# A change to a kernel

A Trainium2 kernel in raw Bass. Each change is traced through the code before it is run; then its result is given, and at the end why.

## The inputs

From the reference program:

~~~python
kernel_name = 'mk_adj_resnorm_d2_adj_r2_981c21'
_drawn_inputs = setup_inputs
def setup_inputs(seed: int=0):
    np.random.seed(seed)
    _w = jnp.asarray
    def _rec_inputs():
        import jax
        import jax.numpy as jnp
        _gk = jax.random.key(seed)
        x = -0.0002928 + 1 * jax.random.normal(jax.random.fold_in(_gk, 1), (4096, 256), jnp.float32)
        _a = jax.random.bernoulli(jax.random.fold_in(_gk, 2), 0.00195312, (4096, 4096))
        _a = jnp.logical_or(_a, jnp.eye(4096, dtype=bool))
        _af = _a.astype(jnp.float32)
        _af = _af * jax.random.uniform(jax.random.fold_in(_gk, 3), (4096, 4096), jnp.float32, 0.05, 1)
        adj = _af
        return (x, adj)
    x, adj = _rec_inputs()
    def _L0_gnn_setup():
        import jax, jax.numpy as jnp
        import numpy as np
        N_NODES = 4096
        DIM = 256
        key = jax.random.key(seed)
        k1, k2, k3, k4 = jax.random.split(key, 4)
        x = jax.random.normal(k1, (N_NODES, DIM), dtype=jnp.float32)
        adj = jax.random.uniform(k2, (N_NODES, N_NODES), dtype=jnp.float32)
        bound = 1.0 / np.sqrt(DIM)
        W = jax.random.uniform(k3, (DIM, DIM), minval=-bound, maxval=bound, dtype=jnp.float32)
        b = jax.random.uniform(k4, (DIM,), minval=-bound, maxval=bound, dtype=jnp.float32)
        return {'x': x, 'adj': adj, 'W': W, 'b': b}
    _L0_gnn_all = _L0_gnn_setup()
    _L0_gnn_in = {k: v for k, v in _L0_gnn_all.items() if k in ('W', 'b')}
    del _L0_gnn_all
    def _L1_gnn_setup():
        import jax, jax.numpy as jnp
        import numpy as np
        N = 4096
        D = 256
        key = jax.random.key(seed)
        ks = jax.random.split(key, 6)
        s = 1.0 / np.sqrt(D)
        return {'x': jax.random.normal(ks[0], (N, D), jnp.float32), 'spatial_encoding': jax.random.normal(ks[1], (N, N), jnp.float32), 'edge_encoding': jax.random.normal(ks[2], (N, N), jnp.float32), 'Wq': jax.random.normal(ks[3], (D, D), jnp.float32) * s, 'bq': jnp.zeros((D,), jnp.float32), 'Wk': jax.random.normal(ks[4], (D, D), jnp.float32) * s, 'bk': jnp.zeros((D,), jnp.float32), 'Wv': jax.random.normal(ks[5], (D, D), jnp.float32) * s, 'bv': jnp.zeros((D,), jnp.float32)}
    _L1_gnn_all = _L1_gnn_setup()
    _L1_gnn_in = {k: v for k, v in _L1_gnn_all.items() if k in ('Wq', 'bq', 'Wk', 'bk', 'Wv', 'bv')}
    del _L1_gnn_all
    return {'x': x, 'adj': adj, 'L0_gnn_W': _L0_gnn_in['W'], 'L0_gnn_b': _L0_gnn_in['b'], 'L1_gnn_Wq': _L1_gnn_in['Wq'], 'L1_gnn_bq': _L1_gnn_in['bq'], 'L1_gnn_Wk': _L1_gnn_in['Wk'], 'L1_gnn_bk': _L1_gnn_in['bk'], 'L1_gnn_Wv': _L1_gnn_in['Wv'], 'L1_gnn_bv': _L1_gnn_in['bv']}
def setup_inputs(seed=0):
    import zlib
    import numpy as np
    out = dict(_drawn_inputs(seed))
    spreads = {'L1_gnn_bq': (0.0, 0.8), 'L1_gnn_bk': (0.0, 0.8), 'L1_gnn_bv': (0.0, 0.1)}
    factors = {}
    for name, (base, spread) in spreads.items():
        noise = np.random.default_rng([zlib.crc32(name.encode()), seed]).standard_normal(out[name].shape)
        drawn = base * np.exp(spread * noise) if base else spread * noise
        out[name] = jnp.asarray(drawn.astype(out[name].dtype))
    for name, factor in factors.items():
        out[name] = (out[name] * factor).astype(out[name].dtype)
    return out
~~~

## The kernel

This version passes the check below. Parts that the changes do not touch are left out, as marked.

~~~python
import concourse.bass as bass
from concourse import mybir
from contextlib import ExitStack
N, D, P = 4096, 256, 128
TILES = N // P
HALVES = D // P
BANK = 512
GROUPS = N // BANK
GT = BANK // P
# ... lines 10 to 16 stand in the diff
NEWTON_STEPS = 3
F32 = mybir.dt.float32
F32R = mybir.dt.float32r
# ... lines 20 to 22 left out
AX_X = mybir.AxisListType.X
def two_layers(nc, xT, x, adjT, adj, w0T, wqT, wkT, wvT, b0, bq, bk, bv, eye, out):
    q_dram = nc.dram_tensor("q_scratch", (TILES, P, 2, HALVES, P), F32, kind="Internal").ap()
    x1_dram = nc.dram_tensor("x1_scratch", (TILES, P, D), F32, kind="Internal").ap()
# ... lines 27 to 50 stand in the diff
        for n in shape[1:]:
            words *= n
# ... lines 53 to 65 stand in the diff
    stats = little("stats", [P, 6])
    mean_var = little("mean_var", [P, 2])
# ... lines 68 to 87 stand in the diff
        w0_ready = sem("w0_ready")
        wq_scaled = sem("wq_scaled")
        w_hi = sem("w_hi")
# ... lines 91 to 97 left out
        a_loaded = [sem(f"a_loaded{i}") for i in range(AC)]
# ... lines 99 to 101 left out
        agg_read = sem("agg_read")
        agg_biased = sem("agg_biased")
        x_loaded = [sem(f"x_loaded{i}") for i in range(2)]
        x_added = sem("x_added")
        x1_ready = sem("x1_ready")
        x1b_ready = sem("x1b_ready")
        x1_stored = [sem(f"x1_stored{i}") for i in range(2)]
        x1b_stored = [sem(f"x1b_stored{i}") for i in range(2)]
# ... lines 110 to 114 left out
        qkv_product = sem("qkv_product")
        qkv_hi = sem("qkv_hi")
# ... lines 117 to 130 stand in the diff
        sum_found = sem("sum_found")
        sum_inverted = sem("sum_inverted")
        o_half = sem("o_half")
        o_read = sem("o_read")
# ... lines 135 to 142 left out
        held = {name: sem(f"held_{name}") for name in ("vector", "gpsimd")}
        def hold(engine, name, semaphore, value):
# ... lines 145 to 153 stand in the diff
                sp.dma_start(x0_raw[:, slot], xT[2 * i + slot]).then_inc(x0_loaded[slot], 16)
            load_x0(0, 0, False)
            load_x0(0, 1, False)
            for n, w in enumerate((wqT, wkT, wvT)):
                sp.dma_start(w_raw[:, n + 1], w).then_inc(w_loaded, 16)
            sp.dma_start(b0_all[:, :], b0.partition_broadcast(P)).then_inc(const_loaded, 16)
            sp.dma_start(bv_all[:, :], bv.partition_broadcast(P)).then_inc(const_loaded, 16)
            sp.dma_start(bq_raw[:, :], bq).then_inc(const_loaded, 16)
            sp.dma_start(bk_col[:, :], bk).then_inc(const_loaded, 16)
            sp.dma_start(ident[:, :], eye).then_inc(const_loaded, 16)
            for c in range(AC):
                sp.dma_start(a_raw[:, c], adjT[0][:, c]).then_inc(a_loaded[c], 16)
# ... lines 166 to 175 left out
            with sp.Fori(1, TILES // 2) as i:
                for slot in range(2):
                    load_a(2 * i + slot)
                    sp.wait_ge(x_added, 2 * i + slot - 1)
                    sp.dma_start(resid[:, slot], x[2 * i + slot]).then_inc(x_loaded[slot], 16)
            sp.wait_ge(a_ready, AC * TILES)
            def load_group(i, slot, again):
                g = 2 * i + slot
                if again:
                    sp.wait_ge(g_transposed, HALVES * (g - 1))
                for s in range(2):
                    sp.wait_ge(x1_stored[s], 16 * GT // 2 * (g + 1))
                sp.dma_start(x1_group[:, slot], x1_dram[bass.ds(GT * g, GT)].rearrange("i p d -> p i d")
                             ).then_inc(g_loaded[slot], 16)
            load_group(0, 0, False)
            load_group(0, 1, False)
# ... lines 192 to 221 stand in the diff
                pe.matmul(bank, left(HI), right(HI), start=first, stop=False)
                pe.matmul(bank, left(HI), right(LO), start=False, stop=False)
                return pe.matmul(bank, left(LO), right(HI), start=False, stop=last)
            def project_rows(bank, slot, pair, w):
                for k in range(2):
                    rows = slice((2 * pair + k) * P, (2 * pair + k + 1) * P)
                    for h in range(HALVES):
                        done = three_passes(bank[:, k * D:(k + 1) * D],
# ... lines 230 to 234 left out
            def y_group(i, slot, again):
                g = 2 * i + slot
                pe.wait_ge(x0_split, g + 1)
                for pair in range(2):
                    bank = s_bank[2 * slot + pair]
# ... lines 240 to 248 left out
            def aggregate(t, slot, again):
                if again:
                    pe.wait_ge(agg_read, t - 1)
                for c in range(AC):
                    pe.wait_ge(a_ready, AC * t + c + 1)
                    for j in range(JA):
                        jt = c * JA + j
                        cols = slice(j * P, (j + 1) * P)
                        pe.matmul(o_bank[slot][:, :], a_split[:, slot, c, HI, cols], rhs_split[:, jt, :, :],
                                  start=(jt == 0), stop=False)
                        done = pe.matmul(o_bank[slot][:, D:2 * D], a_split[:, slot, c, LO, cols],
                                         rhs_split[:, jt, HI, :], start=False, stop=(jt == TILES - 1))
                    done.then_inc(a_used, 1)
            aggregate(0, 0, False)
            aggregate(1, 1, False)
# ... lines 264 to 273 stand in the diff
                for h in range(HALVES):
                    if again:
                        pe.wait_ge(g_split, HALVES * (g - 1) + h + 1)
                    for k in range(GT):
                        done = pe.transpose(t_bank[h][:, k * P:(k + 1) * P],
                                            x1_group[:, slot, k, h * P:(h + 1) * P], ident[:, :])
                    done.then_inc(g_transposed, 1)
            def project_columns(i, slot, which, again):
                g = 2 * i + slot
                for half in range(HALVES):
                    r = 2 * which + half
                    if again:
# ... lines 286 to 294 stand in the diff
                g = 2 * i + slot
                for pair in range(2):
# ... lines 297 to 311 stand in the diff
            qkv_group(0, 1, True, False)
            with pe.Fori(1, GROUPS // 2 - 1) as i:
                qkv_group(i, 0, True, False)
# ... lines 315 to 375 stand in the diff
                act.wait_ge(x0_loaded[slot], 16 * (i + 1))
                if again:
                    act.wait_ge(y_product, 2 * (g - 1))
                act.activation(xT_split[:, slot, HI], x0_raw[:, slot], ACT.Copy).then_inc(x0_hi, 1)
            def y_rows(i, slot):
# ... lines 381 to 387 stand in the diff
            with act.Fori(1, GROUPS // 2) as i:
                y_rows(i - 1, 0)
# ... lines 390 to 392 left out
            y_rows(GROUPS // 2 - 1, 0)
            y_rows(GROUPS // 2 - 1, 1)
            def a_tile(i, slot, again):
                t = 2 * i + slot
                for c in range(AC):
                    act.wait_ge(a_loaded[c], 16 * (t + 1))
                    if again:
                        act.wait_ge(a_used, AC * (t - 2) + c + 1)
                    act.activation(a_split[:, slot, c, HI], a_raw[:, c], ACT.Copy).then_inc(a_hi, 1)
# ... lines 402 to 404 left out
            for n in range(3):
                act.activation(w_split[:, n, HI], w_raw[:, n + 1], ACT.Copy).then_inc(w_hi, 1)
# ... lines 407 to 413 stand in the diff
                    act.wait_ge(g_transposed, HALVES * g + h + 1)
                    if again:
                        act.wait_ge(qkv_product, 6 * (g - 1))
                    act.activation(xT_split[:, slot, HI, h], t_bank[h][:, :], ACT.Copy).then_inc(g_hi, 1)
            def result_hi(i, slot, r, again):
                g = 2 * i + slot
                act.wait_ge(qkv_product, 6 * g + r + 1)
# ... lines 421 to 441 stand in the diff
            qkv_group(0, 1, False, False)
            with act.Fori(1, GROUPS // 2 - 1) as i:
                qkv_group(i, 0, True, False)
# ... lines 445 to 471 stand in the diff
                dve.bn_stats(stats[:, :], acc[:, :]).then_inc(ln_stats, 1)
                hold(dve, "vector", ln_stats, n + 1)
                dve.bn_aggr(mean_var[:, :], stats[:, :]).then_inc(ln_mean, 1)
                dve.wait_ge(ln_mean, n + 1)
                dve.tensor_scalar(var_eps[:, :], mean_var[:, 1:2], EPS, None, ALU.add).then_inc(ln_eps, 1)
# ... lines 477 to 480 left out
                dve.tensor_scalar(rstd[:, :].bitcast(I32), newton_a[:, :].bitcast(I32), -1.0,
                                  float(RSQRT_MAGIC), ALU.mult, ALU.add).then_inc(ln_seed, 1)
                dve.wait_ge(ln_seed, n + 1)
                for k in range(NEWTON_STEPS):
                    before = 3 * NEWTON_STEPS * n + 3 * k
# ... lines 486 to 489 left out
                    dve.wait_ge(ln_newton, before + 2)
                    dve.tensor_tensor(rstd[:, :], rstd[:, :], newton_a[:, :], ALU.mult).then_inc(ln_newton, 1)
                    dve.wait_ge(ln_newton, before + 3)
                return dve.tensor_scalar(write, acc[:, :], mean_var[:, 0:1], rstd[:, :], ALU.subtract, ALU.mult)
            def lo_part(out, whole, hi):
                return dve.tensor_tensor(out, whole, hi.bitcast(F32), ALU.subtract)
            dve.wait_ge(w0_hi, 1)
            lo_part(w0_split[:, LO], w_raw[:, 0], w0_split[:, HI]).then_inc(w0_ready, 1)
            def y_group(i, slot):
                dve.wait_ge(x0_hi, 2 * i + slot + 1)
                lo_part(xT_split[:, slot, LO], x0_raw[:, slot], xT_split[:, slot, HI]).then_inc(x0_split, 1)
            def y_rows(i, slot):
                for pair in range(2):
# ... lines 503 to 509 stand in the diff
            with dve.Fori(1, GROUPS // 2) as i:
                y_rows(i - 1, 0)
# ... lines 512 to 516 left out
            scale = 0.5 * D ** -0.5
            dve.wait_ge(const_loaded, 80)
            dve.tensor_scalar(bq_col[:, :], bq_raw[:, :], scale, None, ALU.mult)
            dve.tensor_scalar(w_raw[:, 1], w_raw[:, 1], scale, None, ALU.mult).then_inc(wq_scaled, 1)
# ... lines 521 to 524 left out
            def first_layer(i, slot, again):
                t = 2 * i + slot
                if again or slot == 1:
                    dve.wait_ge(x1_ready, t)
                dve.wait_ge(a_used, AC * (t + 1))
                dve.tensor_tensor(acc[:, :], o_bank[slot][:, D:2 * D], b0_all[:, :], ALU.add).then_inc(agg_biased, 1)
                dve.wait_ge(agg_biased, t + 1)
                dve.tensor_tensor(acc[:, :], o_bank[slot][:, 0:D], acc[:, :], ALU.add).then_inc(agg_read, 1)
                dve.wait_ge(agg_read, t + 1)
                dve.wait_ge(x_loaded[slot], 16 * (i + 1))
                dve.scalar_tensor_tensor(out=acc[:, :], in0=acc[:, :], scalar=0.0, in1=resid[:, slot, :],
                                         op0=ALU.max, op1=ALU.add).then_inc(x_added, 1)
                dve.wait_ge(x_added, t + 1)
                if again:
                    dve.wait_ge(x1_stored[slot], 16 * i)
                    dve.wait_ge(x1b_ready, t - 1)
                layer_norm(t, normed[:, slot, :]).then_inc(x1_ready, 1)
            a_tile(0, 0)
            a_tile(1, 1)
            for n in range(3):
                dve.wait_ge(w_hi, n + 1)
                lo_part(w_split[:, n, LO], w_raw[:, n + 1], w_split[:, n, HI]).then_inc(w_ready, 1)
            first_layer(0, 0, False)
            a_tile(2, 0)
            first_layer(0, 1, False)
            a_tile(3, 1)
            with dve.Fori(1, TILES // 2 - 1) as i:
                first_layer(i, 0, True)
                a_tile(2 * i + 2, 0)
# ... lines 554 to 561 stand in the diff
                    dve.wait_ge(g_hi, HALVES * g + h + 1)
                    lo_part(xT_split[:, slot, LO, h], t_bank[h][:, :], xT_split[:, slot, HI, h]).then_inc(g_split, 1)
            def result_lo(i, slot, r):
                g = 2 * i + slot
                dve.wait_ge(qkv_hi, 6 * g + r + 1)
# ... lines 567 to 627 stand in the diff
                if again:
                    dve.wait_ge(out_stored[slot], 16 * i)
# ... lines 630 to 655 stand in the diff
            with dve.Fori(2, TILES // 2 - 1) as i:
                step(i, 0, 3, False)
                step(i, 1, 3, False)
            step(TILES // 2 - 1, 0, 3, False)
            step(TILES // 2 - 1, 1, 3, True)
# ... lines 661 to 663 left out
        def _(pool):
# ... lines 665 to 679 left out
            with pool.Fori(0, GROUPS // 2) as i:
                for slot in range(2):
                    g = 2 * i + slot
                    hold(pool, "gpsimd", qkv_ready, 6 * g + HALVES)
                    for k in range(GT):
                        pool.dma_start(q_dram[GT * g + k].rearrange("p s h n -> p (s h) n"),
                                       q_stage[:, slot].bitcast(F32).rearrange("p s h n -> p (s h) n")[:, :, k * P:(k + 1) * P]
                                       ).then_inc(q_stored[slot], 16)
# ... lines 688 to 692 left out
            for slot in range(2):
                pool.wait_ge(out_stored[slot], 16 * TILES // 2)
def kernel(x, adj, L0_gnn_W, L0_gnn_b, L1_gnn_Wq, L1_gnn_bq, L1_gnn_Wk, L1_gnn_bk, L1_gnn_Wv, L1_gnn_bv):
# ... lines 696 to 702 stand in the diff
        return np.ascontiguousarray(np.asarray(b).reshape(HALVES, P).T)
    arrays = {
# ... lines 705 to 711 stand in the diff
        "wkT": features_first(L1_gnn_Wk),
        "wvT": features_first(L1_gnn_Wv),
        "b0": np.ascontiguousarray(L0_gnn_b),
# ... lines 715 to 717 left out
        "eye": np.eye(P, dtype=np.float32),
    }
    nc = bacc.Bacc("TRN2", target_bir_lowering=False, num_devices=1)
    args = [nc.dram_tensor(f"in_{name}", a.shape, mybir.dt.from_np(a.dtype), kind="ExternalInput").ap()
            for name, a in arrays.items()]
# ... lines 723 to 726 stand in the diff
~~~

## The check

Each version is built for the chip and then run in the instruction-level simulator with its race detector on. The run must end, and the outputs must be finite and agree with the reference within bounds. A version can fail by a data race, a semaphore race, a deadlock, NaN or inf, wrong values, a read of memory that it has not written, or a refusal by the build. The simulator fills memory that was never written with NaN and refuses most reads of bytes that still belong to an earlier tile. The race detector takes semaphore waits and drains, with what follows from them, as order. Queue order serves between TensorE's matmuls and transposes, except in the row-tile case below; on another engine it does not order a compute instruction's write after an earlier compute instruction's read, whatever the distance. It also counts as data races, when nothing orders them, two engines on one PSUM bank and 32-partition quadrant, reads included; two matmuls from different row tiles of one tiling mode into one bank and quadrant; and two Pool instructions in which different Q7 cores both read or both write the same 16 partitions, the cores being counted from each operand's start partition. A wait on an engine's compute instruction covers its earlier compute instructions. Most reads of SBUF or PSUM bytes last written under another tensor's name are refused, padding included.

## Change 1, to the kernel above

~~~diff
--- before.py
+++ after.py
@@ -10,7 +10,14 @@
 AC = 4
 ACW = N // AC
 JA = ACW // P
-SC = N // BANK
+SC = 4
+SCW = N // SC
+HC = N // BANK
+S = 32
+QUADS = P // S
+QW = N // QUADS
+PC = 4
+CT = TILES // PC
 EPS = 1e-5
 HI, LO = 0, 1
 RSQRT_MAGIC = 0x5F3759DF
@@ -27,24 +34,29 @@
     x1b_dram = nc.dram_tensor("x1_bv_scratch", (TILES, P, D), F32, kind="Internal").ap()
     base = (nc.sbuf_base + 63) // 64 * 64
     KB = 1024
-    R_RHS, R_K, R_S, R_ADJ, R_SPLIT, R_Q, R_SMALL = (base + k * KB for k in (0, 64, 128, 160, 176, 192, 196))
+    R_RHS, R_K, R_SPLIT, R_Q, R_WORK, R_SMALL = (base + k * KB for k in (0, 64, 128, 144, 148, 196))
     def at(name, shape, dt, offset):
         return nc.alloc_sbuf_tensor_at(name, shape, dt, offset=offset)
     rhs_split = at("rhs_split", [P, TILES, 2, D], F32R, R_RHS)
     a_split = at("a_split", [P, 2, AC, 2, ACW], F32R, R_K)
     k_split = at("k_split", [P, 2, HALVES, N], F32R, R_K)
-    a_raw = at("a_raw", [P, AC, ACW], F32, R_S)
-    x1_group = at("x1_group", [P, 2, GT, D], F32, R_S)
-    q_stage = at("q_stage", [P, 2, 2, HALVES, BANK], F32R, R_S + 8 * KB)
-    w_raw = at("w_raw", [P, 4, HALVES, D], F32, R_S + 24 * KB)
-    scores = at("scores", [P, 2, N], F32, R_S)
-    x0_raw = at("x0_raw", [P, 2, HALVES, BANK], F32, R_ADJ)
-    w_split = at("w_split", [P, 3, 2, HALVES, D], F32R, R_ADJ)
-    adj_ring = at("adj_ring", [P, AC, ACW], F32, R_ADJ)
     xT_split = at("xT_split", [P, 2, 2, HALVES, BANK], F32R, R_SPLIT)
     pT_split = at("pT_split", [P, 4, 2, GT, P], F32R, R_SPLIT)
     w0_split = at("w0_split", [P, 2, HALVES, D], F32R, R_Q)
     q_tile = at("q_tile", [P, 2, 2, HALVES, P], F32R, R_Q)
+    a_raw = at("a_raw", [P, AC, ACW], F32, R_WORK)
+    w_raw = at("w_raw", [P, 4, HALVES, D], F32, R_WORK + 16 * KB)
+    x0_raw = at("x0_raw", [P, 2, HALVES, BANK], F32, R_WORK + 24 * KB)
+    x1_group = at("x1_group", [P, 2, GT, D], F32, R_WORK)
+    q_stage = at("q_stage", [P, 2, 2, HALVES, BANK], F32R, R_WORK + 8 * KB)
+    w_split = at("w_split", [P, 3, 2, HALVES, D], F32R, R_WORK + 24 * KB)
+    b0_all = at("b0_all", [P, D], F32, R_WORK + 36 * KB)
+    bv_all = at("bv_all", [P, D], F32, R_WORK + 37 * KB)
+    x1b = at("x1b", [P, 2, D], F32, R_WORK + 38 * KB)
+    scores = at("scores", [P, N], F32, R_WORK)
+    dealt = at("dealt", [P, QUADS, QW], F32, R_WORK + 16 * KB)
+    pT = at("pT", [P, 2, CT, P], F32, R_WORK + 32 * KB)
+    adj_ring = at("adj_ring", [P, 2, SCW], F32, R_WORK + 40 * KB)
     small = [R_SMALL]
     def little(name, shape, dt=F32):
         words = 1
@@ -53,13 +65,10 @@
         t = at(name, shape, dt, small[0])
         small[0] += (4 * words + 31) // 32 * 32
         return t
-    b0_all = little("b0_all", [P, D])
-    bv_all = little("bv_all", [P, D])
     ident = little("ident", [P, P])
     resid = little("resid", [P, 2, D])
     acc = little("acc", [P, D])
     normed = little("normed", [P, 2, D])
-    x1b = little("x1b", [P, 2, D])
     bq_raw = little("bq_raw", [P, HALVES])
     bq_col = little("bq_col", [P, HALVES])
     bk_col = little("bk_col", [P, HALVES])
@@ -68,20 +77,22 @@
     var_eps = little("var_eps", [P, 1])
     newton_a = little("newton_a", [P, 1])
     rstd = little("rstd", [P, 1])
-    row_max8 = little("row_max8", [P, SC])
+    row_max_of = little("row_max_of", [P, SC])
     row_max = little("row_max", [P, 1])
     neg_max = little("neg_max", [P, 2, 1])
-    row_sum8 = little("row_sum8", [P, 2, SC])
+    row_sum_of = little("row_sum_of", [P, 2, SC])
     row_sum = little("row_sum", [P, 1])
-    inv_sum = little("inv_sum", [P, 1])
+    inv_sum = little("inv_sum", [P, 2, 1])
     with ExitStack() as ctx:
         def psum(name):
             return ctx.enter_context(nc.psum_tensor(name, [P, BANK], F32))
         def sem(name):
             return ctx.enter_context(nc.semaphore(name))
-        s_bank = [psum(f"s_bank{i}") for i in range(4)]
+        s_pair = [ctx.enter_context(nc.psum_tensor(f"s_pair{i}", [P, 2, BANK], F32)) for i in range(2)]
+        s_bank = [s_pair[i // 2][:, i % 2, :] for i in range(4)]
         t_bank = [psum(f"t_bank{i}") for i in range(2)]
         o_bank = [psum(f"o_bank{i}") for i in range(2)]
+        w0_loaded = sem("w0_loaded")
         w_loaded = sem("w_loaded")
         const_loaded = sem("const_loaded")
         w0_hi = sem("w0_hi")
@@ -117,14 +128,15 @@
         qkv_ready = sem("qkv_ready")
         q_stored = [sem(f"q_stored{i}") for i in range(2)]
         q_loaded = [sem(f"q_loaded{i}") for i in range(2)]
-        adj_loaded = [sem(f"adj_loaded{i}") for i in range(AC)]
+        adj_loaded = [sem(f"adj_loaded{i}") for i in range(2)]
+        p_dealt = [sem(f"p_dealt{i}") for i in range(QUADS)]
         x1b_loaded = [sem(f"x1b_loaded{i}") for i in range(2)]
         s_product = sem("s_product")
         s_ready = sem("s_ready")
         max_found = sem("max_found")
         max_ready = sem("max_ready")
         p_ready = sem("p_ready")
-        p_transposed = sem("p_transposed")
+        pT_raw = sem("pT_raw")
         pT_hi = sem("pT_hi")
         pT_ready = sem("pT_ready")
         pv_done = sem("pv_done")
@@ -145,9 +157,14 @@
             engine.wait_ge(semaphore, value)
             engine.sem_inc(held[name], 1)
         block = ctx.enter_context(nc.Block())
+        def by_quadrant(bank):
+            return bank.rearrange("p (a n) -> p a n", a=QUADS)
+        def k_nodes(i, slot, part, half):
+            return (k_split[:, part, half, :].rearrange("p (a n) -> p a n", a=QUADS)
+                    [:, :, bass.ds((2 * i + slot) * P, P)])
         @block.sync
         def _(sp):
-            sp.dma_start(w_raw[:, 0], w0T).then_inc(w_loaded, 16)
+            sp.dma_start(w_raw[:, 0], w0T).then_inc(w0_loaded, 16)
             def load_x0(i, slot, again):
                 if again:
                     sp.wait_ge(x0_split, 2 * i + slot - 1)
@@ -192,30 +209,50 @@
             with sp.Fori(1, GROUPS // 2) as i:
                 for slot in range(2):
                     load_group(i, slot, True)
-            sp.wait_ge(x_added, TILES)
-            for s in range(2):
-                sp.wait_ge(x1b_stored[s], 16 * TILES // 2)
-                sp.wait_ge(q_stored[s], 16 * GT * GROUPS // 2)
+            def load_adj(t, c):
+                sp.dma_start(adj_ring[:, c % 2], adj[t][:, bass.ds(c * SCW, SCW)]).then_inc(adj_loaded[c % 2], 16)
+            load_adj(0, 0)
+            load_adj(0, 1)
+            for slot in range(2):
+                sp.wait_ge(q_stored[slot], 16 * GT)
             for slot in range(2):
                 sp.dma_start(q_tile[:, slot].bitcast(F32), q_dram[slot]).then_inc(q_loaded[slot], 16)
-            sp.wait_ge(qkv_product, 6 * GROUPS)
-            for c in range(AC):
-                sp.dma_start(adj_ring[:, c], adj[0][:, bass.ds(c * ACW, ACW)]).then_inc(adj_loaded[c], 16)
+            sp.wait_ge(x_added, TILES)
+            for slot in range(2):
+                sp.wait_ge(x1b_stored[slot], 16 * TILES // 2)
             for slot in range(2):
                 sp.dma_start(resid[:, slot], x1b_dram[slot]).then_inc(x1b_loaded[slot], 16)
-            def load_adj(t):
-                for c in range(AC):
-                    sp.wait_ge(s_ready, SC * (t - 1) + SC // AC * (c + 1))
-                    sp.dma_start(adj_ring[:, c], adj[t][:, bass.ds(c * ACW, ACW)]).then_inc(adj_loaded[c], 16)
-            load_adj(1)
-            with sp.Fori(1, TILES // 2) as i:
-                for slot in range(2):
-                    t = 2 * i + slot
-                    sp.wait_ge(s_product, SC * (t - 1))
-                    sp.dma_start(q_tile[:, slot].bitcast(F32), q_dram[t]).then_inc(q_loaded[slot], 16)
-                    load_adj(t)
+                sp.wait_ge(q_stored[slot], 16 * GT * GROUPS // 2)
+            def feed(i, slot, before, last):
+                t = 2 * i + slot
+                for c in (2, 3):
+                    sp.wait_ge(s_ready, SC * t + c - 1)
+                    load_adj(t, c)
+                if not last:
+                    if before >= 1:
+                        sp.wait_ge(s_product, SC * t)
+                        sp.dma_start(q_tile[:, 1 - slot].bitcast(F32), q_dram[t + 1]
+                                     ).then_inc(q_loaded[1 - slot], 16)
+                    for c in (0, 1):
+                        sp.wait_ge(s_ready, SC * t + c + 3)
+                        load_adj(t + 1, c)
+                if before >= 2:
                     sp.wait_ge(o_read, t - 1)
                     sp.dma_start(resid[:, slot], x1b_dram[t]).then_inc(x1b_loaded[slot], 16)
+                for a in range(QUADS):
+                    if a == 0 and before >= 1:
+                        sp.wait_ge(pT_raw, PC * t)
+                    sp.wait_ge(p_ready, SC * t + a + 1)
+                    for q in range(QUADS):
+                        sp.dma_start(dealt[a * S:(a + 1) * S, q, :],
+                                     scores[q * S:(q + 1) * S, a * QW:(a + 1) * QW]).then_inc(p_dealt[a], 16)
+            feed(0, 0, 0, False)
+            feed(0, 1, 1, False)
+            with sp.Fori(1, TILES // 2 - 1) as i:
+                feed(i, 0, 2, False)
+                feed(i, 1, 2, False)
+            feed(TILES // 2 - 1, 0, 2, False)
+            feed(TILES // 2 - 1, 1, 2, True)
         @block.tensor
         def _(pe):
             def three_passes(bank, left, right, first, last):
@@ -264,10 +301,9 @@
             with pe.Fori(1, TILES // 2) as i:
                 aggregate(2 * i, 0, True)
                 aggregate(2 * i + 1, 1, True)
-            result_bank = s_bank + o_bank
+            result_bank = s_bank + [o[:, :] for o in o_bank]
             pe.wait_ge(const_loaded, 80)
             pe.wait_ge(w_ready, 3)
-            pe.wait_ge(agg_read, TILES)
             def transpose_group(i, slot, again):
                 g = 2 * i + slot
                 pe.wait_ge(g_loaded[slot], 16 * (i + 1))
@@ -286,9 +322,12 @@
                         pe.wait_ge(qkv_ready, 6 * (g - 1) + r + 1)
                     feats = slice(half * P, (half + 1) * P)
                     for h in range(HALVES):
-                        done = three_passes(result_bank[r][:, :],
+                        done = three_passes(result_bank[r],
                                             lambda part: w_split[:, which, part, h, feats],
-                                            lambda part: xT_split[:, slot, part, h, :],
+                                            lambda part: (
+                                                xT_split[:, slot, part, h, :] if which == 0 else
+                                                xT_split[:, slot, part, h, :].rearrange(
+                                                    "p (w a j) -> p a w j", w=GT, a=QUADS)),
                                             h == 0, h == HALVES - 1)
                     done.then_inc(qkv_product, 1)
             def project_v(i, slot, again):
@@ -297,15 +336,17 @@
                     r = 4 + pair
                     if again:
                         pe.wait_ge(qkv_ready, 6 * (g - 1) + r + 1)
+                    elif pair == 0:
+                        pe.wait_ge(agg_read, TILES)
                     project_rows(result_bank[r], slot, pair,
                                  lambda part, h: w_split[:, 2, part, h, :]).then_inc(qkv_product, 1)
             def qkv_group(i, slot, again, last):
                 g = 2 * i + slot
                 pe.wait_ge(g_split, HALVES * (g + 1))
                 project_columns(i, slot, 0, again)
-                project_columns(i, slot, 1, again)
                 if not last:
                     transpose_group(i + slot, 1 - slot, True)
+                project_columns(i, slot, 1, again)
                 project_v(i, slot, again)
             transpose_group(0, 0, False)
             qkv_group(0, 0, False, False)
@@ -315,61 +356,50 @@
                 qkv_group(i, 1, True, False)
             qkv_group(GROUPS // 2 - 1, 0, True, False)
             qkv_group(GROUPS // 2 - 1, 1, True, True)
+            def score(i, slot, again):
+                t = 2 * i + slot
+                pe.wait_ge(q_loaded[slot], 16 * (i + 1))
+                for c in range(SC):
+                    if again or c >= 2:
+                        pe.wait_ge(s_ready, SC * t + c - 1)
+                    for b in range(2):
+                        cols = slice((2 * c + b) * BANK, (2 * c + b + 1) * BANK)
+                        for h in range(HALVES):
+                            done = three_passes(s_bank[2 * (c % 2) + b],
+                                                lambda part: q_tile[:, slot, part, h, :],
+                                                lambda part: k_split[:, part, h, cols],
+                                                h == 0, h == HALVES - 1)
+                    done.then_inc(s_product, 1)
+            def attend(t, slot, again):
+                if again:
+                    pe.wait_ge(o_read, t - 1)
+                for c in range(HC):
+                    pe.wait_ge(pT_ready, HC * t + c + 1)
+                    for k in range(GT):
+                        jt = c * GT + k
+                        pe.matmul(o_bank[slot][:, :], pT_split[:, c % 4, HI, k, :], rhs_split[:, jt, :, :],
+                                  start=(jt == 0), stop=False)
+                        done = pe.matmul(o_bank[slot][:, D:2 * D], pT_split[:, c % 4, LO, k, :],
+                                         rhs_split[:, jt, HI, :], start=False, stop=(jt == TILES - 1))
+                    done.then_inc(pv_done, 1)
+            pe.wait_ge(qkv_ready, 6 * (GROUPS - 1) + 4)
+            score(0, 0, False)
+            score(0, 1, True)
             pe.wait_ge(qkv_ready, 6 * GROUPS)
-            def score(i, slot, c, again):
-                t = 2 * i + slot
-                if c == 0:
-                    pe.wait_ge(q_loaded[slot], 16 * (i + 1))
-                if again or c >= 4:
-                    pe.wait_ge(s_ready, SC * t + c - 3)
-                cols = slice(c * BANK, (c + 1) * BANK)
-                for h in range(HALVES):
-                    done = three_passes(s_bank[c % 4][:, :],
-                                        lambda part: q_tile[:, slot, part, h, :],
-                                        lambda part: k_split[:, part, h, cols],
-                                        h == 0, h == HALVES - 1)
-                done.then_inc(s_product, 1)
-            def transpose_p(t, slot, c, again):
-                pe.wait_ge(p_ready, SC * t + c + 1)
-                if again or c >= 2:
-                    pe.wait_ge(pT_ready, SC * t + c - 1)
-                for k in range(GT):
-                    lo = c * BANK + k * P
-                    done = pe.transpose(t_bank[c % 2][:, k * P:(k + 1) * P], scores[:, slot, lo:lo + P], ident[:, :])
-                done.then_inc(p_transposed, 1)
-            def attend(t, slot, c, again):
-                if c == 0 and again:
-                    pe.wait_ge(o_read, t - 1)
-                pe.wait_ge(pT_ready, SC * t + c + 1)
-                for k in range(GT):
-                    jt = c * GT + k
-                    pe.matmul(o_bank[slot][:, :], pT_split[:, c % 4, HI, k, :], rhs_split[:, jt, :, :],
-                              start=(jt == 0), stop=False)
-                    done = pe.matmul(o_bank[slot][:, D:2 * D], pT_split[:, c % 4, LO, k, :],
-                                     rhs_split[:, jt, HI, :], start=False, stop=(jt == TILES - 1))
-                done.then_inc(pv_done, 1)
-            def step(i, slot, before, last):
-                t = 2 * i + slot
-                ahead = (i + slot, 1 - slot)
-                for c in range(SC + 2):
-                    if c < SC and not last:
-                        score(*ahead, c, True)
-                    if 1 <= c <= SC:
-                        transpose_p(t, slot, c - 1, before >= 1)
-                    if c >= 2:
-                        attend(t, slot, c - 2, before >= 2)
-            for c in range(SC):
-                score(0, 0, c, False)
-            step(0, 0, 0, False)
-            step(0, 1, 1, False)
+            attend(0, 0, False)
+            score(1, 0, True)
+            attend(1, 1, False)
             with pe.Fori(1, TILES // 2 - 1) as i:
-                step(i, 0, 2, False)
-                step(i, 1, 2, False)
-            step(TILES // 2 - 1, 0, 2, False)
-            step(TILES // 2 - 1, 1, 2, True)
+                score(i, 1, True)
+                attend(2 * i, 0, True)
+                score(i + 1, 0, True)
+                attend(2 * i + 1, 1, True)
+            score(TILES // 2 - 1, 1, True)
+            attend(TILES - 2, 0, True)
+            attend(TILES - 1, 1, True)
         @block.scalar
         def _(act):
-            act.wait_ge(w_loaded, 64)
+            act.wait_ge(w0_loaded, 16)
             act.activation(w0_split[:, HI], w_raw[:, 0], ACT.Copy).then_inc(w0_hi, 1)
             def y_group(i, slot, again):
                 g = 2 * i + slot
@@ -381,7 +411,7 @@
                 for pair in range(2):
                     act.wait_ge(y_product, 2 * (2 * i + slot) + pair + 1)
                     act.activation(rhs_split[:, bass.ds(GT * (2 * i + slot) + 2 * pair, 2), HI, :],
-                                   s_bank[2 * slot + pair][:, :].rearrange("p (k d) -> p k d", k=2),
+                                   s_bank[2 * slot + pair].rearrange("p (k d) -> p k d", k=2),
                                    ACT.Copy).then_inc(y_hi, 1)
             y_group(0, 0, False)
             y_group(0, 1, False)
@@ -407,7 +437,7 @@
             with act.Fori(1, TILES // 2) as i:
                 a_tile(i, 0, True)
                 a_tile(i, 1, True)
-            result_bank = s_bank + o_bank
+            result_bank = s_bank + [o[:, :] for o in o_bank]
             def group_hi(i, slot, again):
                 g = 2 * i + slot
                 for h in range(HALVES):
@@ -421,21 +451,21 @@
                 if r < 2:
                     if again:
                         act.wait_ge(q_stored[slot], 16 * GT * i)
-                    act.activation(q_stage[:, slot, HI, r], result_bank[r][:, :], ACT.Identity,
+                    act.activation(q_stage[:, slot, HI, r], result_bank[r], ACT.Identity,
                                    bias=bq_col[:, r:r + 1]).then_inc(qkv_hi, 1)
                 elif r < 4:
-                    act.activation(k_split[:, HI, r - 2, bass.ds(g * BANK, BANK)], result_bank[r][:, :],
-                                   ACT.Identity, bias=bk_col[:, r - 2:r - 1]).then_inc(qkv_hi, 1)
+                    act.activation(k_nodes(i, slot, HI, r - 2), by_quadrant(result_bank[r]), ACT.Identity,
+                                   bias=bk_col[:, r - 2:r - 1]).then_inc(qkv_hi, 1)
                 else:
                     act.activation(rhs_split[:, bass.ds(GT * g + 2 * (r - 4), 2), HI, :],
-                                   result_bank[r][:, :].rearrange("p (k d) -> p k d", k=2),
+                                   result_bank[r].rearrange("p (k d) -> p k d", k=2),
                                    ACT.Copy).then_inc(qkv_hi, 1)
             def qkv_group(i, slot, again, last):
-                for r in range(4):
+                for r in range(2):
                     result_hi(i, slot, r, again)
                 if not last:
                     group_hi(i + slot, 1 - slot, again or slot == 1)
-                for r in (4, 5):
+                for r in range(2, 6):
                     result_hi(i, slot, r, again)
             group_hi(0, 0, False)
             qkv_group(0, 0, False, False)
@@ -445,27 +475,34 @@
                 qkv_group(i, 1, True, False)
             qkv_group(GROUPS // 2 - 1, 0, True, False)
             qkv_group(GROUPS // 2 - 1, 1, True, True)
-            def step(i, slot, first):
-                t = 2 * i + slot
-                for c in range(SC + 1):
-                    if c < SC:
-                        if c == 0:
-                            act.wait_ge(max_ready, t + 1)
-                        s = scores[:, slot, c * BANK:(c + 1) * BANK]
-                        act.activation(s, s, ACT.Exp, bias=neg_max[:, slot, :], scale=2.0,
-                                       accum_out=row_sum8[:, slot, c:c + 1]).then_inc(p_ready, 1)
-                    if c >= 1:
-                        k = c - 1
-                        act.wait_ge(p_transposed, SC * t + k + 1)
-                        if not (first and k < 4):
-                            act.wait_ge(pv_done, SC * t + k - 3)
-                        act.activation(pT_split[:, k % 4, HI].rearrange("p k n -> p (k n)"),
-                                       t_bank[k % 2][:, :], ACT.Copy).then_inc(pT_hi, 1)
-            step(0, 0, True)
-            step(0, 1, False)
-            with act.Fori(1, TILES // 2) as i:
-                step(i, 0, False)
-                step(i, 1, False)
+            def exp(t, slot, c):
+                if c == 0:
+                    act.wait_ge(max_ready, t + 1)
+                s = scores[:, c * SCW:(c + 1) * SCW]
+                act.activation(s, s, ACT.Exp, bias=neg_max[:, slot, :], scale=2.0,
+                               accum_out=row_sum_of[:, slot, c:c + 1]).then_inc(p_ready, 1)
+            def pT_hi_part(t, c, again):
+                act.wait_ge(pT_raw, PC * t + c // 2 + 1)
+                if again or c >= 4:
+                    act.wait_ge(pv_done, HC * t + c - 3)
+                act.activation(pT_split[:, c % 4, HI], pT[:, c // 2 % 2, c % 2 * GT:(c % 2 + 1) * GT],
+                               ACT.Copy).then_inc(pT_hi, 1)
+            def step(t, slot, before, last):
+                for c in range(4):
+                    pT_hi_part(t, c, before >= 1)
+                for c in range(SC):
+                    if not last:
+                        exp(t + 1, 1 - slot, c)
+                    pT_hi_part(t, 4 + c, True)
+            for c in range(SC):
+                exp(0, 0, c)
+            step(0, 0, 0, False)
+            step(1, 1, 1, False)
+            with act.Fori(1, TILES // 2 - 1) as i:
+                step(2 * i, 0, 2, False)
+                step(2 * i + 1, 1, 2, False)
+            step(TILES - 2, 0, 2, False)
+            step(TILES - 1, 1, 2, True)
         @block.vector
         def _(dve):
             def layer_norm(n, write):
@@ -503,7 +540,7 @@
                     dve.wait_ge(y_hi, 2 * (2 * i + slot) + pair + 1)
                     rows = bass.ds(GT * (2 * i + slot) + 2 * pair, 2)
                     lo_part(rhs_split[:, rows, LO, :],
-                            s_bank[2 * slot + pair][:, :].rearrange("p (k d) -> p k d", k=2),
+                            s_bank[2 * slot + pair].rearrange("p (k d) -> p k d", k=2),
                             rhs_split[:, rows, HI, :]).then_inc(y_ready, 1)
             y_group(0, 0)
             y_group(0, 1)
@@ -554,8 +591,7 @@
                 first_layer(i, 1, True)
                 a_tile(2 * i + 3, 1)
             first_layer(TILES // 2 - 1, 0, True)
-            first_layer(TILES // 2 - 1, 1, True)
-            result_bank = s_bank + o_bank
+            result_bank = s_bank + [o[:, :] for o in o_bank]
             def group_lo(i, slot):
                 g = 2 * i + slot
                 for h in range(HALVES):
@@ -567,61 +603,72 @@
                 if r < 4:
                     hi, lo, bias = (
                         (q_stage[:, slot, HI, r], q_stage[:, slot, LO, r], bq_col[:, r:r + 1]) if r < 2 else
-                        (k_split[:, HI, r - 2, bass.ds(g * BANK, BANK)],
-                         k_split[:, LO, r - 2, bass.ds(g * BANK, BANK)], bk_col[:, r - 2:r - 1]))
-                    dve.scalar_tensor_tensor(out=lo, in0=result_bank[r][:, :], scalar=bias, in1=hi.bitcast(F32),
+                        (k_nodes(i, slot, HI, r - 2), k_nodes(i, slot, LO, r - 2), bk_col[:, r - 2:r - 1]))
+                    whole = result_bank[r] if r < 2 else by_quadrant(result_bank[r])
+                    dve.scalar_tensor_tensor(out=lo, in0=whole, scalar=bias, in1=hi.bitcast(F32),
                                              op0=ALU.add, op1=ALU.subtract).then_inc(qkv_ready, 1)
                 else:
                     rows = bass.ds(GT * g + 2 * (r - 4), 2)
-                    lo_part(rhs_split[:, rows, LO, :], result_bank[r][:, :].rearrange("p (k d) -> p k d", k=2),
+                    lo_part(rhs_split[:, rows, LO, :], result_bank[r].rearrange("p (k d) -> p k d", k=2),
                             rhs_split[:, rows, HI, :]).then_inc(qkv_ready, 1)
             def qkv_group(i, slot, last):
-                for r in range(4):
+                for r in range(2):
                     result_lo(i, slot, r)
                 if not last:
                     group_lo(i + slot, 1 - slot)
-                for r in (4, 5):
+                for r in range(2, 6):
                     result_lo(i, slot, r)
             group_lo(0, 0)
+            first_layer(TILES // 2 - 1, 1, True)
             with dve.Fori(0, GROUPS // 2 - 1) as i:
                 qkv_group(i, 0, False)
                 qkv_group(i, 1, False)
             qkv_group(GROUPS // 2 - 1, 0, False)
             qkv_group(GROUPS // 2 - 1, 1, True)
-            def add_adj(t, slot, c, again):
-                if c % 2 == 0:
-                    dve.wait_ge(adj_loaded[c // 2], 16 * (t + 1))
-                if c == 0 and again:
-                    dve.wait_ge(p_transposed, SC * (t - 1))
+            def add_adj(i, slot, c, again):
+                t = 2 * i + slot
+                dve.wait_ge(adj_loaded[c % 2], 32 * t + 16 * (c // 2 + 1))
+                if again:
+                    dve.wait_ge(p_dealt[c], 16 * QUADS * t)
                 hold(dve, "vector", s_product, SC * t + c + 1)
-                cols = slice(c * BANK, (c + 1) * BANK)
-                dve.tensor_tensor_reduce(out=scores[:, slot, cols], in0=s_bank[c % 4][:, :],
-                                         in1=adj_ring[:, c // 2, (c % 2) * BANK:(c % 2 + 1) * BANK],
+                dve.tensor_tensor_reduce(out=scores[:, c * SCW:(c + 1) * SCW],
+                                         in0=s_pair[c % 2].rearrange("p b n -> p (b n)"),
+                                         in1=adj_ring[:, c % 2, :],
                                          scale=1.0, scalar=-3.0e38, op0=ALU.add, op1=ALU.max,
-                                         accum_out=row_max8[:, c:c + 1]).then_inc(s_ready, 1)
+                                         accum_out=row_max_of[:, c:c + 1]).then_inc(s_ready, 1)
             def whole_max(t, slot):
                 dve.wait_ge(s_ready, SC * (t + 1))
-                dve.tensor_reduce(row_max[:, :], row_max8[:, :], AX_X, ALU.max).then_inc(max_found, 1)
+                dve.tensor_reduce(row_max[:, :], row_max_of[:, :], AX_X, ALU.max).then_inc(max_found, 1)
                 dve.wait_ge(max_found, t + 1)
                 dve.tensor_scalar(neg_max[:, slot, :], row_max[:, :], -2.0, None, ALU.mult).then_inc(max_ready, 1)
+            def transpose_p(t, c, again):
+                if again or c >= 2:
+                    dve.wait_ge(pT_ready, HC * t + 2 * c - 2)
+                if c == 0:
+                    for a in range(QUADS):
+                        dve.wait_ge(p_dealt[a], 16 * QUADS * (t + 1))
+                dve.transpose(pT[:, c % 2].rearrange("p w (q i) -> p q w i", q=QUADS),
+                              dealt[:, :, c * CT * S:(c + 1) * CT * S].rearrange("p q (w i) -> p q w i", i=S)
+                              ).then_inc(pT_raw, 1)
             def pT_lo(t, c):
-                dve.wait_ge(pT_hi, SC * t + c + 1)
-                hi, lo = (pT_split[:, c % 4, part].rearrange("p k n -> p (k n)") for part in (HI, LO))
-                lo_part(lo, t_bank[c % 2][:, :], hi).then_inc(pT_ready, 1)
+                dve.wait_ge(pT_hi, HC * t + c + 1)
+                lo_part(pT_split[:, c % 4, LO], pT[:, c // 2 % 2, c % 2 * GT:(c % 2 + 1) * GT],
+                        pT_split[:, c % 4, HI]).then_inc(pT_ready, 1)
+            def invert_sum(t, slot):
+                dve.tensor_reduce(row_sum[:, :], row_sum_of[:, slot, :], AX_X, ALU.add).then_inc(sum_found, 1)
+                dve.wait_ge(sum_found, t + 1)
+                dve.reciprocal(inv_sum[:, slot, :], row_sum[:, :]).then_inc(sum_inverted, 1)
             def residual(i, slot, again):
                 t = 2 * i + slot
                 if again:
                     dve.wait_ge(out_ready, t)
-                dve.tensor_reduce(row_sum[:, :], row_sum8[:, slot, :], AX_X, ALU.add).then_inc(sum_found, 1)
-                dve.wait_ge(sum_found, t + 1)
-                dve.reciprocal(inv_sum[:, :], row_sum[:, :]).then_inc(sum_inverted, 1)
                 dve.wait_ge(sum_inverted, t + 1)
-                dve.wait_ge(pv_done, SC * (t + 1))
+                dve.wait_ge(pv_done, HC * (t + 1))
                 dve.wait_ge(x1b_loaded[slot], 16 * (i + 1))
-                dve.scalar_tensor_tensor(out=acc[:, :], in0=o_bank[slot][:, D:2 * D], scalar=inv_sum[:, :],
+                dve.scalar_tensor_tensor(out=acc[:, :], in0=o_bank[slot][:, D:2 * D], scalar=inv_sum[:, slot, :],
                                          in1=resid[:, slot, :], op0=ALU.mult, op1=ALU.add).then_inc(o_half, 1)
                 dve.wait_ge(o_half, t + 1)
-                dve.scalar_tensor_tensor(out=acc[:, :], in0=o_bank[slot][:, 0:D], scalar=inv_sum[:, :],
+                dve.scalar_tensor_tensor(out=acc[:, :], in0=o_bank[slot][:, 0:D], scalar=inv_sum[:, slot, :],
                                          in1=acc[:, :], op0=ALU.mult, op1=ALU.add).then_inc(o_read, 1)
                 dve.wait_ge(o_read, t + 1)
             def second_norm(i, slot, again):
@@ -630,26 +677,37 @@
                 layer_norm(TILES + 2 * i + slot, normed[:, slot, :]).then_inc(out_ready, 1)
             def step(i, slot, before, last):
                 t = 2 * i + slot
-                behind = (i - 1 + slot, 1 - slot)
-                for c in range(SC + 1):
-                    if c < SC and not last:
-                        add_adj(t + 1, 1 - slot, c, before >= 1)
-                        if c == SC - 1:
-                            whole_max(t + 1, 1 - slot)
-                    if c >= 1:
-                        pT_lo(t, c - 1)
-                    if c == 2 and before >= 1:
-                        residual(*behind, before >= 2)
-                    if c == 4 and before >= 1:
-                        second_norm(*behind, before >= 3)
+                behind, ahead = (i - 1 + slot, 1 - slot), (i + slot, 1 - slot)
+                for c in range(PC):
+                    transpose_p(t, c, before >= 1)
+                    if c < 2:
+                        pT_lo(t, 2 * c)
+                        pT_lo(t, 2 * c + 1)
+                    if c == 2:
+                        invert_sum(t, slot)
+                    if not last:
+                        add_adj(*ahead, c, True)
+                if not last:
+                    whole_max(t + 1, 1 - slot)
+                if before >= 1:
+                    residual(*behind, before >= 2)
+                pT_lo(t, 4)
+                pT_lo(t, 5)
+                if before >= 1:
+                    second_norm(*behind, before >= 3)
+                pT_lo(t, 6)
+                pT_lo(t, 7)
+            for slot in range(2):
+                dve.wait_ge(q_stored[slot], 16 * GT * GROUPS // 2)
+                dve.wait_ge(x1_stored[slot], 16 * TILES // 2)
+            dve.wait_ge(x1b_ready, TILES)
+            dve.wait_ge(x1_ready, TILES)
+            for slot in range(2):
+                dve.wait_ge(x1b_stored[slot], 16 * TILES // 2)
             for c in range(SC):
                 add_adj(0, 0, c, False)
             whole_max(0, 0)
             step(0, 0, 0, False)
-            for slot in range(2):
-                dve.wait_ge(x1_stored[slot], 16 * TILES // 2)
-            dve.wait_ge(x1b_ready, TILES)
-            dve.wait_ge(x1_ready, TILES)
             step(0, 1, 1, False)
             step(1, 0, 2, False)
             step(1, 1, 3, False)
@@ -696,7 +754,11 @@
     import numpy as np
     import concourse.bacc as bacc
     from concourse.bass_utils import run_bass_kernel_spmd
-    x, adj = np.asarray(x), np.asarray(adj)
+    def tile_order(a):
+        a = np.asarray(a)
+        return a.reshape(QUADS, TILES, S, -1).transpose(1, 0, 2, 3).reshape(a.shape)
+    x, adj = tile_order(x), tile_order(adj)
+    adj_tiled = tile_order(adj.T).T
     def features_first(w):
         return np.ascontiguousarray(np.asarray(w).T.reshape(HALVES, P, D).transpose(1, 0, 2))
     def column(b):
@@ -705,7 +767,7 @@
         "xT": np.ascontiguousarray(x.reshape(GROUPS, BANK, HALVES, P).transpose(0, 3, 2, 1)),
         "x": np.ascontiguousarray(x.reshape(TILES, P, D)),
         "adjT": np.ascontiguousarray(
-            adj.reshape(TILES, P, AC, JA, P).transpose(0, 4, 2, 3, 1)).reshape(TILES, P, AC, ACW),
+            adj_tiled.reshape(TILES, P, AC, JA, P).transpose(0, 4, 2, 3, 1)).reshape(TILES, P, AC, ACW),
         "adj": np.ascontiguousarray(adj.reshape(TILES, P, N)),
         "w0T": features_first(L0_gnn_W),
         "wqT": features_first(L1_gnn_Wq),
@@ -723,4 +785,4 @@
     out = nc.dram_tensor("out", (TILES, P, D), F32, kind="ExternalOutput").ap()
     two_layers(nc, *args, out)
     r = run_bass_kernel_spmd(nc, [{f"in_{name}": a for name, a in arrays.items()}], core_ids=[0])
-    return r.results[0]["out"].reshape(N, D)
+    return np.ascontiguousarray(r.results[0]["out"].reshape(TILES, QUADS, S, D).transpose(1, 0, 2, 3)).reshape(N, D)
~~~

### Trace

1. Hunks in order.
- Constants: SC becomes 4 chunks of SCW=1024; HC=8, QUADS=4, QW=1024, PC=4, CT=8.
- Layout: one 48 KB R_WORK region holds staging, then scores, dealt, pT and adj_ring.
- Small tiles: row_max_of, row_sum_of, two-slot inv_sum.
- PSUM: s_pair, two tensors of two banks each; s_bank becomes views of them.
- Semaphores: new w0_loaded, p_dealt[4], pT_raw; adj_loaded now 2.
- SP: w0T increments w0_loaded; `feed` loads adj, q and resid, and deals P.
- PE: K columns reordered, agg_read wait moved, `score`/`attend` redone, PE transposes of P removed.
- ACT: `act.wait_ge(w_loaded, 64)` becomes `act.wait_ge(w0_loaded, 16)`; k_nodes; exp and pT_hi_part.
- DVE: the last first_layer moves later; 32x32 transposes; new waits before scores.
- Host: tile_order of x, adj and the output.

2. Space. R_WORK runs from 148 to 196 KB. Offsets: a_raw 0-16, w_raw 16-24, x0_raw 24-32, x1_group 0-8, q_stage 8-24, w_split 24-36, b0 36, bv 37, x1b 38-40; later scores 0-16, dealt 16-32, pT 32-40, adj_ring 40-48. The small tiles shrink by 4 KB. PSUM: 4+2+2 = 8 banks. It fits.

3. Does q_stage, now on top of w_raw and a_raw, overwrite live bytes? ACT writes q_stage after qkv_product, which PE raises after `pe.wait_ge(w_ready, 3)`. The w_ready instructions are the last DVE reads of w_raw, and they follow ACT's w_hi. PE has also waited for every a_ready. Closed.

4. Do scores, dealt and pT overwrite live staging? Before add_adj, DVE waits for q_stored (both slots), x1_stored, x1b_ready, x1_ready and x1b_stored. b0_all is read by DVE's agg_biased operations, each of which is waited on. The last w_split and x1_group reads are PE's, covered by s_product. dealt is first written after p_ready 1, which follows max_ready and s_product. adj_ring has bytes of its own.

5. The removed `act.wait_ge(w_loaded, 64)`: what else did it order? Before, w_loaded counted four loads, w0T plus wqT, wkT, wvT; ACT waited for all four, and w0_hi carried that order to DVE. Now `sp.dma_start(w_raw[:, n + 1], w).then_inc(w_loaded, 16)` brings w_loaded to only 48, and the replacement waits for w0_loaded only. Consumers: DVE runs `dve.tensor_scalar(w_raw[:, 1], w_raw[:, 1], scale, ...)` behind `dve.wait_ge(const_loaded, 80)`; ACT reads `w_raw[:, n + 1]` into w_split; DVE's lo_part reads it again.

6. Does const_loaded 80 order the three weight loads? Those five DMAs are issued on SP after the weight loads, but the Trainium skill's DMA page states that completion is not FIFO per issuing engine and that only the full 16 means all data landed. So const_loaded says nothing certain about wqT.

7. Can an unseen line hold a wait on w_loaded? An unchanged wait of 64 would never be met with 48 and would hang. Before DVE's scaling, lines 512 to 516 have room for the three remaining loop lines (as in ACT's 390 to 392) and the two closing y_rows calls; ACT's 402 to 404 fit two a_tile calls and one wait. No printed line waits on w_loaded after the change. Other chains: x0_loaded, a_loaded and w0_loaded count other DMAs. So the load of w_raw[:, 1] and DVE's read and write of it are unordered, and ACT's reads of w_raw[:, 2] and [:, 3] likewise.

8. The deal and transpose. dealt[32a+i, q, n] = P[32q+i, 1024a+n]. Block w of chunk c gives pT[32a+j, w, 32q+i] = P[32q+i, 1024a+32(8c+w)+j]. tile_order puts original node 1024a+32t+j at partition 32a+j of tile t, so pT tile 8c+w matches rhs_split tile 8c+w. K is stored at a*1024+g*128+w*32+j, the original order, as adj's columns are. Values agree.

9. Counts. Chunk 2 of tile 0 waits for adj_loaded[0] at 32; SP loads it after s_ready 1. For t=1, chunk 0 waits for 48, loaded after s_ready 3. p_dealt[c] at 64t frees scores chunk c. transpose_p(t,0) waits for pT_ready 8t-2, the last use of pT slot 0. dealt is refilled only after pT_raw 4t. q_tile reloads after s_product 4t.

10. A cycle in the steady state? Middle trip, t=10: DVE's step(10) runs transposes 0-3 needing only pT_lo 0-3, adds tile 11 and finds its maximum. ACT's exp for 11 follows; pT_hi_part(10,4) needs pv_done 81 from attend(10), which PE runs after score(11), which needs only add_adj(11,0) and (11,1). residual(9) needs attend(9), queued before score(11). SP's o_read 10 for feed(11) comes from that residual(9). No cycle. In the last trip step(31) makes no new scores and attend(31) frees the ring.

11. The moved last first_layer: group_lo(0,0) needs g_hi, from x1 tiles 0-3 and a_ready 128, and every a_tile precedes it on DVE. PE's agg_read 32 now comes before project_v, and DVE runs that layer before result_lo. row_sum rewritten at t+1: whole_max(t+1) waits for s_ready raised after reciprocal(t), which covers its read. Closed.

12. Weighing. The rest of the redesign holds together on the printed lines. The fault met first is step 5's: three weight loads that nothing waits for, read and rewritten by DVE and read by ACT. It holds on every schedule as a missing order, even where the data has landed by then. Forecast: the race detector reports a data race on w_raw.

Verdict before the run: it fails with a data race (chance of passing: 17 in 100).

### Result

The version passed the check.

## Why change 1 passed

A near version failed with a data race:

~~~text
RaceCondition: Single-core race (core 0)
WRITE(row_sum_of_84) without proper synchronization with prior op READ(row_sum_of_84) which is DVE instruction #849, but this WRITE is only synchronized with DVE instructions through #848.
Prior Instruction I-3794 : DVE TensorReduce out=[dt.float32@row_sum_85_set:[[1, 128], [1, 1]]] in=[dt.float32@row_sum_of_84_set:[[8, 128], [1, 4]]] op=AluOpType.add axis=AxisListType.X  update:S[sum_found]++1
[cut]
~~~

From that version to this one:

~~~diff
--- before.py
+++ after.py
@@ -83,5 +83,5 @@
     row_sum_of = little("row_sum_of", [P, 2, SC])
     row_sum = little("row_sum", [P, 1])
-    inv_sum = little("inv_sum", [P, 1])
+    inv_sum = little("inv_sum", [P, 2, 1])
     with ExitStack() as ctx:
         def psum(name):
@@ -655,18 +655,19 @@
                 lo_part(pT_split[:, c % 4, LO], pT[:, c // 2 % 2, c % 2 * GT:(c % 2 + 1) * GT],
                         pT_split[:, c % 4, HI]).then_inc(pT_ready, 1)
+            def invert_sum(t, slot):
+                dve.tensor_reduce(row_sum[:, :], row_sum_of[:, slot, :], AX_X, ALU.add).then_inc(sum_found, 1)
+                dve.wait_ge(sum_found, t + 1)
+                dve.reciprocal(inv_sum[:, slot, :], row_sum[:, :]).then_inc(sum_inverted, 1)
             def residual(i, slot, again):
                 t = 2 * i + slot
                 if again:
                     dve.wait_ge(out_ready, t)
-                dve.tensor_reduce(row_sum[:, :], row_sum_of[:, slot, :], AX_X, ALU.add).then_inc(sum_found, 1)
-                dve.wait_ge(sum_found, t + 1)
-                dve.reciprocal(inv_sum[:, :], row_sum[:, :]).then_inc(sum_inverted, 1)
                 dve.wait_ge(sum_inverted, t + 1)
                 dve.wait_ge(pv_done, HC * (t + 1))
                 dve.wait_ge(x1b_loaded[slot], 16 * (i + 1))
-                dve.scalar_tensor_tensor(out=acc[:, :], in0=o_bank[slot][:, D:2 * D], scalar=inv_sum[:, :],
+                dve.scalar_tensor_tensor(out=acc[:, :], in0=o_bank[slot][:, D:2 * D], scalar=inv_sum[:, slot, :],
                                          in1=resid[:, slot, :], op0=ALU.mult, op1=ALU.add).then_inc(o_half, 1)
                 dve.wait_ge(o_half, t + 1)
-                dve.scalar_tensor_tensor(out=acc[:, :], in0=o_bank[slot][:, 0:D], scalar=inv_sum[:, :],
+                dve.scalar_tensor_tensor(out=acc[:, :], in0=o_bank[slot][:, 0:D], scalar=inv_sum[:, slot, :],
                                          in1=acc[:, :], op0=ALU.mult, op1=ALU.add).then_inc(o_read, 1)
                 dve.wait_ge(o_read, t + 1)
@@ -683,4 +684,6 @@
                         pT_lo(t, 2 * c)
                         pT_lo(t, 2 * c + 1)
+                    if c == 2:
+                        invert_sum(t, slot)
                     if not last:
                         add_adj(*ahead, c, True)
~~~

The place that broke in the near version is the row sum. `exp` writes `row_sum_of[:, slot, c:c + 1]` two tiles later into the same slot, and the latest DVE instruction that it waits for is the one behind `act.wait_ge(max_ready, t + 1)`.

In the near version the sum's `tensor_reduce` stood in `residual`, which `step` calls for the previous tile after `whole_max(t + 1, 1 - slot)`. The max_ready that releases the new `exp` therefore preceded the reduce on DVE. That fits the message: the write is synchronized "through #848", and the reduce reading `row_sum_of` is #849. The rule is the check's: a wait on an engine's compute instruction covers its earlier compute instructions, not a later one.

Now `if c == 2: invert_sum(t, slot)` stands before `whole_max`, so that max_ready, and every later one, covers the read. The sums are complete by then: `transpose_p` at c = 0 waits for all four p_dealt at 64(t + 1), and each deal follows its `p_ready`.

Because `invert_sum(t + 1)` now precedes `residual` for tile t, one `inv_sum` would be overwritten. `inv_sum` with two slots keeps them apart, and a slot returns only at t + 2, after o_read.

The trace in hindsight. Step 6 is where the forecast went wrong. It rejected `dve.wait_ge(const_loaded, 80)` by the DMA page's rule that completion is not FIFO per issuing engine, and took that for the checker's rule. The same page says that a DMA's increment on each SDMA engine lands only after every earlier write from that engine, and SP issues the three weight loads before the five const_loaded DMAs, all of them over 128 partitions. Likely the detector counts them as ordered by that, with ACT covered through later SP loads such as `a_loaded`; no message names the pair. For the chip this was not run, and the simulator's pass does not prove it.

Step 7's closing sentence, that the weight loads and their readers on DVE and ACT are unordered, rests on step 6 and did not hold for this checker either. Step 12 ranked that gap as certain on every schedule; it was not for this checker. Step 11 closed `row_sum` but never asked who overwrites `row_sum_of`. Comparing `act.wait_ge(max_ready, t + 1)` with the place of `invert_sum` would have shown that risk and its cure.

To carry over. When a reduction is moved among pipelined steps, check that the read of a reused slot comes before the signal that lets another engine refill it. For DMA order, separate what the checker counts from what the DMA page promises.
